# A change to a kernel

A Trainium2 kernel in raw Bass. Each change is traced through the code before it is run; then its result is given, and at the end why.

## The inputs

The reference program's inputs, by name, type and shape:

~~~text
x: float32 [512, 512]
src: int32 [8192]
dst: int32 [8192]
edge_attr_8: float32 [8192, 8]
L0_gnn_Wq: float32 [512, 512]
L0_gnn_bq: float32 [512]
L0_gnn_Wk: float32 [512, 512]
L0_gnn_bk: float32 [512]
L0_gnn_Wv: float32 [512, 512]
L0_gnn_bv: float32 [512]
L0_gnn_Wo: float32 [512, 512]
L0_gnn_bo: float32 [512]
L0_gnn_ln1_g: float32 [512]
L0_gnn_ln1_b: float32 [512]
L0_gnn_ln2_g: float32 [512]
L0_gnn_ln2_b: float32 [512]
L0_gnn_W1: float32 [512, 1024]
L0_gnn_b1: float32 [1024]
L0_gnn_W2: float32 [1024, 512]
L0_gnn_b2: float32 [512]
L1_gnn_W_l: float32 [512, 512]
L1_gnn_b_l: float32 [512]
L1_gnn_W_r: float32 [512, 512]
L1_gnn_gamma: float32 [512]
L1_gnn_beta: float32 [512]
L2_gnn_W1: float32 [512, 1024]
L2_gnn_b1: float32 [1024]
L2_gnn_W2: float32 [1024, 512]
L2_gnn_b2: float32 [512]
L3_gnn_eps: float32 []
L3_gnn_W1: float32 [512, 512]
L3_gnn_b1: float32 [512]
L3_gnn_W2: float32 [512, 512]
L3_gnn_b2: float32 [512]
L3_gnn_gamma: float32 [512]
L3_gnn_beta: float32 [512]
~~~

## The kernel

This version passes the check below. Parts that the changes do not touch are left out, as marked.

~~~python
from collections import namedtuple
from contextlib import ExitStack
import concourse.bass as bass
from concourse import mybir
ALU = mybir.AluOpType
ACT = mybir.ActivationFunctionType
AX = mybir.AxisListType
F32 = mybir.dt.float32
F32R = mybir.dt.float32r
BF16 = mybir.dt.bfloat16
F16 = mybir.dt.float16
I32 = mybir.dt.int32
U32 = mybir.dt.uint32
P = 128
N = 512
D = 512
F = 1024
H = 8
DH = D // H
E = 8192
NT = N // P
FT = F // P
ET = E // P
BS = 16
NB = N // BS
BT = 3
GT = NB * BT
FIRST = 4 * BT
CAP = BT * P
REC_SLOTS = GT * P
FAR = float(1 << 20)
REC = 2 + H
EARLY = ET // 4
LN_EPS = 1e-5
NO_EDGE = -1e30
M_FLOOR = -1e25
W_SHIFT = 60.0
TINY = 1e-37
COLS = {}
# ... lines 40 to 42 left out
N_COLS = sum(t for _, t in COLS.values())
ROWS = ("bv", "bo", "b2_0", "b2_2", "b2_3", "gamma3", "beta3")
Place = namedtuple("Place", ("full", "rounded"))
def gnn_kernel(nc, x, src, dst, bias, eps, cols, rows, wq, wk, wv, wo, w1_0, w2_0,
               wl_t, wr_t, w1_2, w2_2, w1_3t, w2_3t, out):
    ctx = ExitStack()
    with ctx:
        def sb(name, shape, dt=F32):
            return ctx.enter_context(nc.sbuf_tensor(name, shape, dt))
        def sb_rounded(name, shape):
            at = nc.sbuf_base
            assert at % 32 == 0
            return sb(name, shape), nc.alloc_sbuf_tensor_at(name + "_rounded", shape, F32R, offset=at)
        def sem(name):
            return ctx.enter_context(nc.semaphore(name))
        def k_major(w):
            return w.rearrange("(k p) n -> p k n", p=P)
        x_sb = sb("x_sb", [P, NT, D])
        h_sb, h_sb_r = sb_rounded("h_sb", [P, NT, D])
        z_sb, z_sb_r = sb_rounded("z_sb", [P, NT, D])
# ... lines 63 to 82 left out
        iota_n = sb("iota_n", [P, N], F16)
# ... lines 84 to 86 left out
        before = sb("before", [P, P])
# ... lines 88 to 95 left out
        earlier = sb("earlier", [P, NB])
# ... lines 97 to 140 left out
        def both(view, full, rounded):
            return Place(view(full), view(rounded))
        h_at = both(lambda a: a[:, :, :], h_sb, h_sb_r)
        z_at = both(lambda a: a[:, :, :], z_sb, z_sb_r)
        t_at = both(lambda a: a[:, :, :], t_sb, t_sb_r)
        spare_at = both(lambda a: a[:, :, :, :].rearrange("p t h d -> p (t h d)")[:, 0:NT * D].rearrange(
            "p (t n) -> p t n", t=NT), v_sb, v_sb_r)
        t_lo = both(lambda a: a[:, 3, :, :], wslot, wslot_r)
        wide_at = both(lambda a: a[:, :, :], wide, wide_r)
        wide_lo = both(lambda a: a[:, 1:3, :, :].rearrange("p s t n -> p (s t) n"), wslot, wslot_r)
        c1_hi, c1_lo = both(lambda a: a[:, :, :], q_t, q_t_r), both(lambda a: a[:, :, :], k_t, k_t_r)
        c2_hi = both(lambda a: a[:, NT:, :], wide, wide_r)
        c2_lo = both(lambda a: a[:, 0, :, :], wslot, wslot_r)
        def unit(n):
            return both(lambda a: a[:, n * FT:(n + 1) * FT, :], big, big_r)
        weights = {"w1_0": (unit(0), unit(1)), "w2_0": (unit(2), unit(3)), "w_lr": (unit(0), unit(1)),
                   "w1_2": (unit(2), unit(3)), "w2_2": (unit(0), unit(1)), "w_3": (unit(2), unit(3))}
        def colp(name, t):
            a, _ = COLS[name]
            return col[:, a + t:a + t + 1]
        def rowp(name):
            return row_bc[:, ROWS.index(name), :]
        bank = [ctx.enter_context(nc.psum_tensor(f"bank{i}", [P, 512], F32)) for i in range(8)]
        sorted_d = nc.dram_tensor("sorted_records", [GT * P, REC], F32)
        S = {name: sem(name) for name in (
# ... lines 166 to 197 left out
        def _(sp):
            sp.wait_ge(S["empties"], 1)
            def clear():
                sp.dma_start(sorted_d[:, :].rearrange("(p s g) r -> p s (g r)", p=P, s=4),
                             empty.unsqueeze(1).broadcast_to([P, 4, GT * REC // 4])).then_inc(S["cleared"], 16)
# ... lines 203 to 211 left out
            sp.dma_start(wslot[:, 3, :, :], k_major(wo)).then_inc(S["wo_in"], 16)
            sp.wait_ge(S["turned"], NT)
            sp.wait_ge(S["earlier_ready"], 1)
            rounds = sp.value_load(rounds_i[0:1, 0:1], min_val=1, max_val=E // CAP + 1)
            with nc.sync.Fori(0, rounds) as r:
                sp.wait_ge(S["round_built"], r + 1)
                sp.wait_ge(S["scattered"], 16 * ET * r + 16 * ET)
                sp.dma_start(srec.rearrange("p g r -> p (g r)"),
                             sorted_d[:, :].rearrange("(p g) r -> p (g r)", p=P)).then_inc(S["srec_in"], 16)
                sp.wait_ge(S["srec_in"], 16 * r + 16)
                clear()
                sp.wait_ge(S["cleared"], 16 * r + 32)
# ... lines 224 to 229 left out
            sp.wait_ge(S["pv_mm"], H)
            def load(name, matrix, half=None):
                to = weights[name][0].full
                if half is not None:
                    to = to[:, half * NT:(half + 1) * NT, :]
                elif matrix.shape[1] == F:
                    to = to.rearrange("p (k a) n -> p k (a n)", a=2)
                sp.dma_start(to, k_major(matrix)).then_inc(S[name + "_in"], 16)
            load("w1_0", w1_0)
            load("w2_0", w2_0)
            sp.wait_ge(S["ff1_mm"], FT)
            load("w_lr", wl_t, 0)
            load("w_lr", wr_t, 1)
# ... lines 243 to 245 left out
            load("w2_2", w2_2)
            sp.wait_ge(S["gcn1_mm"], FT)
            load("w_3", w1_3t, 0)
            load("w_3", w2_3t, 1)
            for t in range(NT):
                sp.wait_ge(S["out_ready"], t + 1)
                sp.dma_start(out[t * P:(t + 1) * P, :], z_sb[:, t, :]).then_inc(S["out_done"], 16)
            sp.wait_ge(S["out_done"], 16 * NT)
        @block.gpsimd
        def _(pool):
            nc.gpsimd.memset(empty, -1.0).then_inc(S["empties"], 1)
            nc.gpsimd.iota(iota_i[:, :], [[1, N]], base=0, channel_multiplier=0).then_inc(S["pool_order"], 1)
            nc.gpsimd.memset(keep, 1.0).then_inc(S["kept"], 1)
            nc.gpsimd.memset(ident[:, :], 0.0).then_inc(S["pool_order"], 1)
            nc.gpsimd.memset(ones[:, :], 1.0).then_inc(S["pool_order"], 1)
            pool.wait_ge(S["pool_order"], 3)
            nc.gpsimd.affine_select(out=ident[:, :], in_=ident[:, :], compare_op=ALU.not_equal, fill=1.0,
                                    base=0, pattern=[[-1, P]], channel_multiplier=1).then_inc(S["consts"], 1)
            nc.gpsimd.affine_select(out=before[:, :], in_=ones[:, :], compare_op=ALU.is_gt, fill=0.0,
                                    base=0, pattern=[[1, P]], channel_multiplier=-1).then_inc(S["consts"], 1)
            pool.wait_ge(S["bias_top"], 1)
            nc.gpsimd.partition_all_reduce(bmax_all[:, :], bmax[:, :], P,
# ... lines 268 to 273 left out
            with nc.gpsimd.Fori(0, rounds) as r:
# ... lines 275 to 277 left out
                for t in range(ET):
# ... lines 279 to 284 left out
                    ).then_inc(S["scattered"], 16)
                pool.wait_ge(S["srec_in"], 16 * r + 16)
                pool.sem_inc(S["rest_steps"], 1)
                def split(n, ins):
                    ins.then_inc(S["rest_steps"], 1)
                    pool.wait_ge(S["rest_steps"], r * 7 + 2 * n)
                    pool.sem_inc(S["rest_steps"], 1)
# ... lines 292 to 314 left out
            def link(ins):
                order[0] += 1
                ins.then_inc(S["loop_steps"], 1)
                pool.wait_ge(S["loop_steps"], order[0])
            def weight_lo(name, loaded=16):
                lo, hi = weights[name]
                for q in range(4):
                    part = slice(q * FT // 4, (q + 1) * FT // 4)
                    pool.wait_ge(S[name + "_hi"], q + 1)
                    nc.gpsimd.tensor_tensor(lo.rounded[:, part, :], lo.full[:, part, :], hi.rounded[:, part, :].bitcast(F32),
                                            ALU.subtract).then_inc(S[name + "_lo"], 1)
            def split_lo(name, t, whole, hi, ready=None, before=0):
                hi_by, before_hi, lo_by, _ = parts[name]
                if ready:
                    pool.wait_ge(S[ready], before + t + 1)
                pool.wait_ge(S[hi_by], before_hi + t + 1)
                nc.gpsimd.tensor_tensor(whole.rounded[:, t, :], whole.full[:, t, :],
                                        hi.rounded[:, t, :].bitcast(F32), ALU.subtract).then_inc(S[lo_by], 1)
            def c1_parts(row, done):
                for t in range(NT):
                    link(nc.gpsimd.tensor_tensor(c1_lo.full[:, t, :], c1[:, t, :], row[:, :], ALU.mult))
                    link(nc.gpsimd.tensor_scalar(c1_hi.rounded[:, t, :], c1_lo.full[:, t, :], 1.0, None, ALU.mult))
                    nc.gpsimd.tensor_tensor(c1_lo.rounded[:, t, :], c1_lo.full[:, t, :], c1_hi.rounded[:, t, :].bitcast(F32),
                                            ALU.subtract).then_inc(S[done], 1)
            pool.wait_ge(S["eps_in"], 16)
            link(nc.gpsimd.tensor_scalar(gin_c[:, :], gin_c[:, :], 1.0, None, ALU.add))
            link(nc.gpsimd.tensor_scalar(loop_i[:, :], ident[:, :], gin_c[:, 0:1], None, ALU.mult))
            for t in range(NT):
                pool.wait_ge(S["wo_hi"], t + 1)
                nc.gpsimd.tensor_tensor(t_lo.rounded[:, t, :], t_lo.full[:, t, :],
                                        c1_hi.rounded[:, t, :].bitcast(F32), ALU.subtract).then_inc(S["wo_lo"], 1)
            pool.wait_ge(S["c1_ready"], NT)
            for t in range(NT):
# ... lines 348 to 350 left out
            weight_lo("w1_0")
            pool.wait_ge(S["z_ready"], 2 * NT)
            for t in range(NT):
                link(nc.gpsimd.tensor_tensor(h_sb[:, t, :], h_sb[:, t, :], rowp("b2_0"), ALU.add))
                nc.gpsimd.tensor_tensor(h_sb[:, t, :], h_sb[:, t, :], x_sb[:, t, :], ALU.add
                                        ).then_inc(S["base_ready"], 1)
            weight_lo("w2_0")
            pool.wait_ge(S["wo_mm"], NT)
            pool.wait_ge(S["rcnt_ready"], 1)
            c1_parts(rcnt_bc, "mean_c1_ready")
# ... lines 361 to 385 left out
        def _(act):
# ... lines 387 to 392 left out
            def ln_std(n, t):
                act.wait_ge(S["ln_var"], n * NT + t + 1)
                nc.scalar.activation(std[:, t:t + 1], mv[:, t, 1:2], ACT.Sqrt, bias=eps_c[:, 0:1]
                                     ).then_inc(S["ln_std"], 1)
            def twice(name, t, whole, hi, source, function, done, between=None, **kw):
                nc.scalar.activation(hi.rounded[:, t, :], source, function, **kw).then_inc(S[parts[name][0]], 1)
                if between:
                    between()
                nc.scalar.activation(whole.full[:, t, :], source, function, **kw).then_inc(S[done], 1)
            def ln_relu_parts(n, name, whole, hi, done, ahead=False):
                for t in range(NT):
                    if t == 0 or not ahead:
                        ln_std(n, t)
                    act.wait_ge(S["ln_coef"], n * NT + t + 1)
                    twice(name, t, whole, hi, x_sb[:, t, :], ACT.Relu, done,
                          between=(lambda: ln_std(n, t + 1)) if ahead and t < NT - 1 else None,
                          bias=shift[:, t:t + 1], scale=rstd[:, t:t + 1])
            def ln_relu(n, to, done):
                for t in range(NT):
                    ln_std(n, t)
                    act.wait_ge(S["ln_coef"], n * NT + t + 1)
                    nc.scalar.activation(to[:, t, :], x_sb[:, t, :], ACT.Relu, bias=shift[:, t:t + 1],
                                         scale=rstd[:, t:t + 1]).then_inc(S[done], 1)
            def weight_hi(name, q):
                part = slice(q * FT // 4, (q + 1) * FT // 4)
                lo, hi = weights[name]
                nc.scalar.copy(hi.rounded[:, part, :], lo.full[:, part, :]).then_inc(S[name + "_hi"], 1)
            def to_t(done, banks, to=t_sb, gain=None, offset=None):
                for t in range(NT):
                    act.wait_ge(S["turned"], done + t + 1)
                    kw = {}
                    if gain:
                        kw = dict(bias=colp(offset, t), scale=colp(gain, t))
                    nc.scalar.activation(to[:, t, :], bank[banks + t][:, :], ACT.Identity, **kw
                                         ).then_inc(S["t_ready"], 1)
# ... lines 428 to 443 left out
            for t in range(NT):
                act.wait_ge(S["k_mm"], t + 1)
                nc.scalar.activation(k_t[:, t, :], bank[t][:, :], ACT.Identity, bias=colp("bk", t)
                                     ).then_inc(S["k_ready"], 1)
            act.wait_ge(S["earlier_ready"], 1)
            rounds = act.value_load(rounds_i[0:1, 0:1], min_val=1, max_val=E // CAP + 1)
# ... lines 450 to 458 left out
            def exps(h):
                for t in range(NT):
                    act.wait_ge(S["lowered"], h * NT + t + 1)
                    nc.scalar.activation(score[h % 3][:, t, :], score[h % 3][:, t, :], ACT.Exp
                                         ).then_inc(S["e_ready"], 1)
# ... lines 464 to 480 left out
            for t in range(NT):
                nc.scalar.copy(c1_hi.rounded[:, t, :], t_lo.full[:, t, :]).then_inc(S["wo_hi"], 1)
            to_t(NT, 0, c1_lo.full)
            for t in range(NT):
                ln_std(2, t)
                if t == 0:
                    act.wait_ge(S["w1_0_in"], 16)
                    weight_hi("w1_0", 0)
                if t < NT - 1:
                    weight_hi("w1_0", t + 1)
            nc.scalar.activation(dinv_c[:, :], deg[:, :], ACT.Sqrt, bias=1.0).then_inc(S["deg_std"], 1)
            to_t(2 * NT, 0, t_lo.full, "ln2_g", "ln2_b")
            act.wait_ge(S["deg_ready"], 3)
            nc.scalar.activation(dinv_bc[:, :], dinv_bc[:, :], ACT.Sqrt, bias=1.0).then_inc(S["deg_std"], 1)
            for f in range(FT):
                act.wait_ge(S["ff1_mm"], f + 1)
                twice("ff_mid", f, wide_lo, wide_at, bank[(4 + f) % 8][:, :], ACT.Silu, "ff1_ready",
                      bias=colp("b1_0", f))
                if f == 0:
                    act.wait_ge(S["w2_0_in"], 16)
                if f < 4:
                    weight_hi("w2_0", f)
            ln_relu_parts(3, "h1", h_at, z_at, "h_ready")
            for t in range(NT):
                act.wait_ge(S["agg1_mm"], t + 1)
                nc.scalar.copy(wide_lo.full[:, t, :], bank[t][:, :]).then_inc(S["mean_ready"], 1)
            to_t(3 * NT, 4, t_lo.full)
            for t in range(NT):
                act.wait_ge(S["lin1_mm"], t + 1)
                nc.scalar.activation(z_sb[:, t, :], bank[t][:, :], ACT.Identity, bias=colp("b_l", t)
                                     ).then_inc(S["lin1_ready"], 1)
                act.wait_ge(S["bn_var"], t + 1)
                nc.scalar.activation(std[:, t:t + 1], mv[:, t, 1:2], ACT.Sqrt, bias=eps_c[:, 0:1]
                                     ).then_inc(S["bn_std"], 1)
                act.wait_ge(S["bn_coef"], t + 1)
                nc.scalar.activation(bn_t[:, t, :], z_sb[:, t, :], ACT.Relu, bias=shift[:, t:t + 1],
                                     scale=rstd[:, t:t + 1]).then_inc(S["bn_ready"], 1)
            ln_relu_parts(4, "y", z_at, spare_at, "y_ready", ahead=True)
            for t in range(NT):
                act.wait_ge(S["agg2_mm"], t + 1)
                nc.scalar.copy(t_lo.full[:, t, :], bank[t][:, :]).then_inc(S["agg2_ready"], 1)
            for f in range(FT):
                act.wait_ge(S["gcn1_mm"], f + 1)
                twice("gcn_mid", f, wide_lo, wide_at, bank[(4 + f) % 8][:, :], ACT.Relu, "gcn1_ready",
                      bias=colp("b1_2", f))
            for t in range(NT):
                act.wait_ge(S["gcn2_mm"], t + 1)
                twice("gcn_out", t, z_at, spare_at, bank[4 + t][:, :], ACT.Identity, "gcn2_ready",
                      scale=dinv_c[:, t:t + 1])
            ln_relu_parts(5, "h3", h_at, t_at, "h_ready", ahead=True)
            for t in range(NT):
                act.wait_ge(S["agg3_mm"], t + 1)
                nc.scalar.copy(z_sb[:, t, :], bank[4 + t][:, :]).then_inc(S["agg3_ready"], 1)
            for t in range(NT):
                act.wait_ge(S["gin1_mm"], t + 1)
                twice("gin_mid", t, wide_lo, wide_at, bank[t][:, :], ACT.Relu, "gin1_ready", bias=colp("b1_3", t))
            for t in range(NT):
                ln_std(6, t)
        @block.vector
        def _(dve):
            order = [0]
            def link(ins):
                order[0] += 1
                ins.then_inc(S["vector_order"], 1)
                dve.wait_ge(S["vector_order"], order[0])
            def mark(ins):
                order[0] += 1
                ins.then_inc(S["vector_order"], 1)
            def settle():
                dve.wait_ge(S["vector_order"], order[0])
            def split_hi(name, t, whole, hi):
                nc.vector.tensor_copy(hi.rounded[:, t, :], whole.full[:, t, :]).then_inc(S[parts[name][0]], 1)
            def split_lo(name, t, whole, hi, lo=None):
                hi_by, before_hi, lo_by, _ = parts[name]
                dve.wait_ge(S[hi_by], before_hi + t + 1)
                to = whole if lo is None else lo
                nc.vector.tensor_tensor(to.rounded[:, t, :], whole.full[:, t, :], hi.rounded[:, t, :].bitcast(F32),
                                        ALU.subtract).then_inc(S[lo_by], 1)
            def weight_hi(name, loaded=16):
                lo, hi = weights[name]
                dve.wait_ge(S[name + "_in"], loaded)
                for q in range(4):
                    part = slice(q * FT // 4, (q + 1) * FT // 4)
                    nc.vector.tensor_copy(hi.rounded[:, part, :], lo.full[:, part, :]
                                          ).then_inc(S[name + "_hi"], 1)
            def moments(t, source, done):
                link(nc.vector.bn_stats(stats[:, t, :], source[:, t, :]))
                nc.vector.bn_aggr(mv[:, t, :], stats[:, t, :]).then_inc(S[done], 1)
            def ln_coef(n, t, divided=False):
                c = slice(t, t + 1)
                dve.wait_ge(S["ln_std"], n * NT + t + 1)
                link(nc.vector.reciprocal(rstd[:, c], std[:, c]))
                if divided:
                    link(nc.vector.tensor_tensor(rstd[:, c], rstd[:, c], dinv_c[:, c], ALU.mult))
                nc.vector.scalar_tensor_tensor(out=shift[:, c], in0=mv[:, t, 0:1], scalar=-1.0, in1=rstd[:, c],
                                               op0=ALU.mult, op1=ALU.mult).then_inc(S["ln_coef"], 1)
            def ln_plain(n, t, source):
                dve.wait_ge(S["ln_coef"], n * NT + t + 1)
                nc.vector.tensor_scalar(z_sb[:, t, :], source[:, t, :], rstd[:, t:t + 1], shift[:, t:t + 1],
                                        ALU.mult, ALU.add).then_inc(S["z_ready"], 1)
            nc.vector.memset(eps_c[:, :], LN_EPS).then_inc(S["eps_column"], 1)
            mark(nc.vector.memset(v_sb[:, :, :, DH:DH + 1], 1.0))
            dve.wait_ge(S["pool_order"], 1)
            mark(nc.vector.tensor_copy(iota_n[:, :], iota_i[:, :]))
            mark(nc.vector.tensor_copy(iota_b[:, :], iota_i[:, 0:NB]))
            settle()
# ... lines 587 to 612 left out
            def ranks(c):
                n = c.stop - c.start
                link(nc.vector.tensor_tensor(pf[:, :, c], pf[:, :, c],
                                             earlier[:, :].unsqueeze(2).broadcast_to([P, NB, n]), ALU.add))
                link(nc.vector.tensor_tensor(pf[:, :, c], pf[:, :, c], oh[:, :, c], ALU.mult))
                link(nc.vector.tensor_reduce(rank_f[:, c], pf[:, :, c].rearrange("p b t -> p t b"), AX.X, ALU.add))
                link(nc.vector.tensor_single_scalar(rank_f[:, c], rank_f[:, c], -1.0, ALU.add))
            INDEX_STEPS = 8
            def make_rows(base, c, done):
                at = [0]
                def step(ins):
                    at[0] += 1
                    ins.then_inc(S["index_steps"], 1)
                    dve.wait_ge(S["index_steps"], base + at[0])
                if type(base) is not int:
                    dve.wait_ge(S["index_steps"], base)
                near_i, near_f, rank = near_i_all[:, c], near_f_all[:, c], rank_f[:, c]
                step(nc.vector.tensor_scalar(near_i, rank, 0.0, float(CAP - 1), ALU.max, ALU.min))
# ... lines 631 to 638 left out
                nc.vector.scalar_tensor_tensor(out=row_i[:, c], in0=near_f, scalar=FAR, in1=near_i,
                                               op0=ALU.mult, op1=ALU.add).then_inc(S[done], 1)
                nc.vector.tensor_single_scalar(rank, rank, -float(CAP), ALU.add).then_inc(S["index_steps"], 1)
            ranks(slice(0, EARLY))
# ... lines 643 to 678 left out
            with nc.vector.Fori(0, rounds) as r:
                dve.wait_ge(S["srec_in"], 16 * r + 16)
                def split(n, ins):
                    ins.then_inc(S["split_steps"], 1)
                    dve.wait_ge(S["split_steps"], r * 7 + n)
# ... lines 684 to 693 left out
                def two_blocks(i):
                    for u in range(2):
                        for q in range(BT):
                            dve.wait_ge(S["wd_used"], r * GT + i * (2 * BT) + (u * BT + q + 1))
                            nc.vector.tensor_scalar(d_ring[:, u * BT + q, :], iota_n[:, :],
                                                    srec[:, bass.ds(i * (2 * BT) + (u * BT + q), 1), 1], None,
                                                    ALU.is_equal)
                        g = bass.ds(i * (2 * BT) + u * BT, BT)
# ... lines 702 to 722 left out
            def peaks(h):
                s, k = score[h % 3], peak[:, 2 * (h % 2):2 * (h % 2) + 2, :]
                dve.wait_ge(S["score_ready"], h * NT + 2)
                if h >= 2:
                    dve.wait_ge(S["peak_mm"], h - 1)
                nc.vector.tensor_tensor(k[:, 0, :], s[:, 0, :], s[:, 1, :], ALU.max).then_inc(S["peak_steps"], 1)
                dve.wait_ge(S["score_ready"], h * NT + 4)
                nc.vector.tensor_tensor(k[:, 1, :], s[:, 2, :], s[:, 3, :], ALU.max).then_inc(S["peak_steps"], 1)
                dve.wait_ge(S["peak_steps"], 2 * h + 2)
                nc.vector.tensor_tensor(k[:, 0, :], k[:, 0, :], k[:, 1, :], ALU.max).then_inc(S["peaks"], 1)
# ... lines 733 to 745 left out
            def lower(h):
                dve.wait_ge(S["floor_mm"], h + 1)
                for t in range(NT):
                    s = score[h % 3][:, t, :]
                    nc.vector.tensor_tensor(s, s, bank[5][:, :], ALU.subtract).then_inc(S["lowered"], 1)
            def normalise(h):
                dve.wait_ge(S["pv_mm"], h + 1)
                o = bank[6 + h % 2][:, 0:NT * (DH + 1)].rearrange("p (t d) -> p t d", t=NT)
                link(nc.vector.tensor_single_scalar(rsum[:, h % 2, :], o[:, :, DH], TINY, ALU.max))
                link(nc.vector.reciprocal(rsum[:, h % 2, :], rsum[:, h % 2, :]))
                nc.vector.tensor_tensor(z_sb[:, :, h * DH:(h + 1) * DH], o[:, :, 0:DH],
                                        rsum[:, h % 2, :].unsqueeze(2).broadcast_to([P, NT, DH]), ALU.mult
                                        ).then_inc(S["att_ready"], 1)
            for n in range(H + 3):
                if n >= 2 and n - 2 < H:
                    lower(n - 2)
                if n >= 1 and n - 1 < H:
                    diags(n - 1)
                if n < H:
# ... lines 765 to 776 left out
                if n == NT:
                    dve.wait_ge(S["rows_in"], 16 * (len(ROWS) - 1))
                if NT <= n < 2 * NT:
                    mark(nc.vector.tensor_tensor(h_sb[:, n - NT, :], h_sb[:, n - NT, :], rowp("bo"), ALU.add))
            settle()
            for t in range(NT):
                dve.wait_ge(S["t_ready"], NT + t + 1)
                split_hi("att", t, c1_lo, t_at)
                split_lo("att", t, c1_lo, t_at)
            for t in range(NT):
                dve.wait_ge(S["wo_mm"], t + 1)
                link(nc.vector.tensor_tensor(h_sb[:, t, :], bank[4 + t][:, :], h_sb[:, t, :], ALU.add))
                moments(t, h_sb, "ln_var")
                ln_coef(2, t)
                ln_plain(2, t, h_sb)
            for t in range(NT):
                dve.wait_ge(S["t_ready"], 2 * NT + t + 1)
                split_hi("ff_in", t, t_lo, t_at)
                split_lo("ff_in", t, t_lo, t_at)
            dve.wait_ge(S["deg_ready"], 2)
            nc.vector.tensor_single_scalar(rcnt_bc[:, :], dinv_bc[:, :], 1.0, ALU.max).then_inc(S["deg_ready"], 1)
# ... lines 798 to 805 left out
            for t in range(NT):
# ... lines 807 to 811 left out
                dve.wait_ge(S["h_ready"], NT + t + 1)
                split_lo("h1", t, h_at, z_at, spare_at)
                if t == NT - 2:
                    weight_hi("w_lr", 32)
# ... lines 816 to 818 left out
            for t in range(NT):
                dve.wait_ge(S["t_ready"], 3 * NT + t + 1)
                split_hi("h1_t", t, t_lo, t_at)
                split_lo("h1_t", t, t_lo, t_at)
            for t in range(NT):
                mark(nc.vector.tensor_tensor(x_sb[:, t, :], x_sb[:, t, :], h_sb[:, t, :], ALU.add))
            settle()
            weight_hi("w1_2")
            for t in range(NT):
                c = slice(t, t + 1)
                dve.wait_ge(S["lin1_ready"], t + 1)
                moments(t, z_sb, "bn_var")
                dve.wait_ge(S["bn_std"], t + 1)
                link(nc.vector.reciprocal(rstd[:, c], std[:, c]))
# ... lines 833 to 837 left out
            for t in range(NT + 1):
# ... lines 839 to 842 left out
                if t >= 1:
                    ln_coef(4, t - 1, divided=True)
            for t in range(NT):
                dve.wait_ge(S["agg2_ready"], t + 1)
                split_hi("gcn_in", t, t_lo, t_at)
            weight_hi("w2_2")
            for f in range(FT):
                dve.wait_ge(S["gcn1_ready"], f + 1)
                split_lo("gcn_mid", f, wide_lo, wide_at)
            weight_hi("w_3", 32)
            for t in range(NT):
                dve.wait_ge(S["gcn2_ready"], t + 1)
                split_lo("gcn_out", t, z_at, spare_at)
            dve.wait_ge(S["c2_ready"], NT)
            for t in range(NT):
                nc.vector.tensor_copy(c2_hi.rounded[:, t, :], c2[:, t, :]).then_inc(S["c2_hi_ready"], 1)
            for t in range(NT + 1):
                if t < NT:
                    dve.wait_ge(S["agg2b_mm"], t + 1)
                    link(nc.vector.tensor_tensor(h_sb[:, t, :], bank[t][:, :], rowp("b2_2"), ALU.add))
                    link(nc.vector.scalar_tensor_tensor(out=x_sb[:, t, :], in0=h_sb[:, t, :], scalar=0.0,
                                                        in1=x_sb[:, t, :], op0=ALU.max, op1=ALU.add))
                    moments(t, x_sb, "ln_var")
                if t >= 1:
                    ln_coef(5, t - 1)
            for t in range(NT):
                dve.wait_ge(S["agg3_ready"], t + 1)
                split_hi("gin_in", t, z_at, spare_at)
            dve.wait_ge(S["h_ready"], 3 * NT)
            for t in range(NT):
                mark(nc.vector.tensor_tensor(x_sb[:, t, :], x_sb[:, t, :], rowp("beta3"), ALU.add))
            settle()
            for t in range(NT):
                dve.wait_ge(S["gin1_ready"], t + 1)
                split_lo("gin_mid", t, wide_lo, wide_at)
            for t in range(NT):
                c = slice(t, t + 1)
                dve.wait_ge(S["gin2_mm"], t + 1)
                link(nc.vector.tensor_tensor(h_sb[:, t, :], bank[4 + t][:, :], rowp("b2_3"), ALU.add))
                moments(t, h_sb, "ln_var")
                dve.wait_ge(S["ln_var"], 6 * NT + t + 1)
                mark(nc.vector.scalar_tensor_tensor(out=z_sb[:, t, :], in0=h_sb[:, t, :], scalar=mv[:, t, 0:1],
                                                    in1=rowp("gamma3"), op0=ALU.subtract, op1=ALU.mult))
                dve.wait_ge(S["ln_std"], 6 * NT + t + 1)
                link(nc.vector.reciprocal(rstd[:, c], std[:, c]))
                nc.vector.scalar_tensor_tensor(out=z_sb[:, t, :], in0=z_sb[:, t, :], scalar=rstd[:, c],
                                               in1=x_sb[:, t, :], op0=ALU.mult, op1=ALU.add
                                               ).then_inc(S["out_ready"], 1)
        @block.tensor
        def _(pe):
            def tile(ap, t):
                return ap[:, t * P:(t + 1) * P]
            def turn(source, first, done):
                for c in range(NT):
                    for t in range(NT):
                        last = nc.tensor.transpose(tile(bank[first + c], t), tile(source[:, t, :], c), ident[:, :])
                    last.then_inc(S[done], 1)
            def turn_by_row(source, first, ready, base, done):
                for t in range(NT):
                    pe.wait_ge(S[ready], base + t + 1)
                    for c in range(NT):
                        last = nc.tensor.transpose(tile(bank[first + c], t), tile(source[:, t, :], c), ident[:, :])
                        if t == NT - 1:
                            last.then_inc(S[done], 1)
            def halves(hi, lo, n=NT):
                return [(hi.rounded[:, k, :], lo.rounded[:, k, :]) for k in range(n)]
            def reads(name, n=NT):
                hi_by, before_hi, lo_by, before_lo = parts[name]
                return [((S[hi_by], before_hi + k + 1), (S[lo_by], before_lo + k + 1)) for k in range(n)]
            def product_by_row(banks, lhs, rhs, ready, done):
                for k, (a, r) in enumerate(zip(lhs, rhs)):
                    pe.wait_ge(*ready[k][0])
                    for m, b in enumerate(banks):
                        nc.tensor.matmul(bank[b][:, :], tile(a[0], m), r[0], start=(k == 0), stop=False)
                    pe.wait_ge(*ready[k][1])
                    for m, b in enumerate(banks):
                        nc.tensor.matmul(bank[b][:, :], tile(a[0], m), r[1], start=False, stop=False)
                        last = nc.tensor.matmul(bank[b][:, :], tile(a[1], m), r[0], start=False,
                                                stop=(k == len(lhs) - 1))
                        if k == len(lhs) - 1:
                            last.then_inc(S[done], 1)
            def product_in_parts(banks, lhs, rhs, ready, done):
                for m, b in enumerate(banks):
                    for k, (a, r) in enumerate(zip(lhs, rhs)):
                        if ready and m == 0:
                            pe.wait_ge(*ready[k][0])
                        nc.tensor.matmul(bank[b][:, :], tile(a[0], m), r[0], start=(k == 0), stop=False)
                    for k, (a, r) in enumerate(zip(lhs, rhs)):
                        if ready and m == 0:
                            pe.wait_ge(*ready[k][1])
                        nc.tensor.matmul(bank[b][:, :], tile(a[0], m), r[1], start=False, stop=False)
                        last = nc.tensor.matmul(bank[b][:, :], tile(a[1], m), r[0], start=False,
                                                stop=(k == len(lhs) - 1))
                    last.then_inc(S[done], 1)
            def weight(name, n=FT):
                pe.wait_ge(S[name + "_hi"], 4)
                pe.wait_ge(S[name + "_lo"], 4)
                lo, hi = weights[name]
                if n == NT:
                    lo, hi = (Place(*(v.rearrange("p (k a) n -> p k (a n)", a=2) for v in a)) for a in (lo, hi))
                return halves(hi, lo, n)
            def product(banks, lhs, rhs, done, ready=None, base=0):
                for m, b in enumerate(banks):
                    for k, (a, r) in enumerate(zip(lhs, rhs)):
                        if ready and m == 0:
                            pe.wait_ge(S[ready], base + k + 1)
                        last = nc.tensor.matmul(bank[b][:, :], tile(a, m), r, start=(k == 0),
                                                stop=(k == len(lhs) - 1))
                    last.then_inc(S[done], 1)
            def ks(a, n=NT):
                return [a[:, k, :] for k in range(n)]
            lo, hi = (0, 1, 2, 3), (4, 5, 6, 7)
            pe.wait_ge(S["consts"], 2)
            pe.wait_ge(S["edge_sums"], 1)
            tot = prefix.rearrange("p (b t) -> p b t", b=NB)[:, :, ET - 1]
            nc.tensor.matmul(bank[7][:, 0:NB], before[:, :], tot, start=True, stop=True).then_inc(S["edge_bases"], 1)
            nc.tensor.matmul(bank[7][:, NB:2 * NB], ones[:, :], tot, start=True, stop=True
                             ).then_inc(S["edge_bases"], 1)
            turn_by_row(z_sb, 0, "z_ready", 0, "turned")
            pe.wait_ge(S["wq_in"], 16)
            pe.wait_ge(S["earlier_ready"], 1)
            product(hi, ks(wslot[:, 0, :, :]), ks(t_sb), "q_mm", "t_ready")
            pe.wait_ge(S["wk_in"], 16)
            product(lo, ks(wslot[:, 1, :, :]), ks(t_sb), "k_mm")
            pe.wait_ge(S["wv_in"], 16)
            pe.wait_ge(S["q_ready"], NT)
            product(hi, ks(t_sb), ks(wslot[:, 2, :, :]), "v_mm")
            pe.wait_ge(S["v_ready"], NT)
            pe.sem_inc(S["wd_used"], 2 * BT)
            rounds = pe.value_load(rounds_i[0:1, 0:1], min_val=1, max_val=E // CAP + 1)
            with nc.tensor.Fori(0, rounds) as r:
                with nc.tensor.Fori(0, NB // 2) as i:
                    for u in range(2):
                        pe.wait_ge(S["b_out"], r * NB + i * 2 + (u + 1))
                        pe.wait_ge(S["wd_ready"], r * NB + i * 2 + (u + 1))
                        for q in range(BT):
                            slot = u * BT + q
                            for j in range(NT):
                                to = tile(d_ring[:, slot, :], j)
                                for k in range(3):
                                    nc.tensor.matmul(tile(bank[4 + u], j), to, w_ring[:, slot, k, :],
                                                     start=(q == j == k == 0),
                                                     stop=(q == BT - 1 and j == NT - 1 and k == 2))
                                last = nc.tensor.matmul(bank[6 + u][:, j * BS:(j + 1) * BS], to, own_hot[:, bass.ds(i * (2 * BT) + slot, 1), :],
                                                        start=(q == j == 0), stop=False)
                            last.then_inc(S["wd_used"], 1)
                        nc.tensor.matmul(bank[6 + u][:, NT * BS:NT * BS + BS], ident_b[:, :], ident_b[:, 0:BS],
                                         start=False, stop=True).then_inc(S["b_mm"], 1)
            pe.wait_ge(S["b_ready"], rounds * NB + 2)
            turn(c2, 4, "c2_turned")
            def scores(h):
                r = slice((h % 2) * DH, (h % 2 + 1) * DH)
                for t in range(NT):
                    if h == 0:
                        pe.wait_ge(S["no_edge_ready"], t + 1)
                    else:
                        pe.wait_ge(S["score_ready"], (h - 1) * NT + t + 1)
                    b = bank[t][:, :]
                    nc.tensor.matmul(b, ident_b[:, :], no_edge[:, t, :], start=True, stop=False)
                    nc.tensor.matmul(b, k_t[r, h // 2, t * P:(t + 1) * P], q_t[r, h // 2, :], start=False,
                                     stop=True).then_inc(S["st_mm"], 1)
            def peaks_turned(h):
                pe.wait_ge(S["peaks"], h + 1)
                if h == 0:
                    pe.wait_ge(S["c1_ready"], NT)
                if h >= 1:
                    pe.wait_ge(S["diag_ready"], h)
                for t in range(NT):
                    last = nc.tensor.transpose(tile(bank[4], t), tile(peak[:, 2 * (h % 2), :], t), ident[:, :])
                last.then_inc(S["peak_mm"], 1)
            def floor_row(h):
                pe.wait_ge(S["diag_ready"], h + 1)
                if h >= 1:
                    pe.wait_ge(S["lowered"], h * NT)
                nc.tensor.matmul(bank[5][:, :], ones[:, :], diag[:, h % 2, :, :].rearrange("p t c -> p (t c)"),
                                 start=True, stop=True).then_inc(S["floor_mm"], 1)
            def weighted(h):
                pe.wait_ge(S["p_ready"], (h + 1) * NT - (NT // 2 if h == H - 1 else 0))
                if h == H - 1:
                    pe.wait_ge(S["last_p_ready"], NT // 2)
                if h >= 2:
                    pe.wait_ge(S["att_ready"], h - 1)
                for m in range(NT):
                    o = bank[6 + h % 2][:, m * (DH + 1):(m + 1) * (DH + 1)]
                    for t in range(NT):
                        last = nc.tensor.matmul(o, tile(big[:, t * H + h, :], m), v_sb[:, t, h, :],
                                                start=(t == 0), stop=(t == NT - 1))
                last.then_inc(S["pv_mm"], 1)
            for n in range(H + 3):
                if n < H:
                    scores(n)
                if n == H:
                    pe.wait_ge(S["score_ready"], H * NT)
                    for k in range(NT):
                        last = nc.tensor.matmul(bank[0][:, :], ones[:, :], c1[:, k, :], start=(k == 0),
                                                stop=(k == NT - 1))
                    last.then_inc(S["deg_mm"], 1)
                if n >= 1 and n - 1 < H:
                    peaks_turned(n - 1)
                if n >= 3:
                    weighted(n - 3)
                if n >= 1 and n - 1 < H:
                    floor_row(n - 1)
            pe.wait_ge(S["deg_ready"], 2)
            pe.wait_ge(S["att_ready"], H)
            turn(z_sb, 0, "turned")
            pe.wait_ge(S["wo_in"], 16)
            pe.wait_ge(S["wo_hi"], NT)
            pe.wait_ge(S["wo_lo"], NT)
            product_in_parts(hi, halves(t_at, c1_lo), halves(c1_hi, t_lo), reads("att"), "wo_mm")
            turn_by_row(z_sb, 0, "z_ready", NT, "turned")
            product_in_parts(hi + lo, weight("w1_0", NT), halves(t_at, t_lo), reads("ff_in"), "ff1_mm")
            pe.wait_ge(S["ff1_ready"], NT)
            product_in_parts(hi, halves(wide_at, wide_lo, FT), weight("w2_0"), reads("ff_mid", FT), "ff2_mm")
            pe.wait_ge(S["mean_c1_ready"], NT)
            product_by_row(lo, halves(z_at, spare_at), halves(c1_hi, c1_lo), reads("h1"), "agg1_mm")
            pe.wait_ge(S["ln_coef"], 4 * NT)
            turn(h_sb, 4, "turned")
            w_lr = weight("w_lr")
            def back(t):
                pe.wait_ge(S["bn_ready"], t + 1)
                for c in range(NT):
                    last = nc.tensor.transpose(tile(bank[4 + c], t), tile(bn_t[:, t, :], c), ident[:, :])
                    if t == NT - 1:
                        last.then_inc(S["back_mm"], 1)
            for m in range(NT):
                if m == 0:
                    pe.wait_ge(S["mean_ready"], NT)
                product_in_parts([m], [(tile(a, m), tile(b, m)) for a, b in w_lr],
                                 halves(wide_at, wide_lo) + halves(t_at, t_lo),
                                 reads("mean") + reads("h1_t") if m == 0 else None, "lin1_mm")
                if m >= 1:
                    back(m - 1)
            back(NT - 1)
            pe.wait_ge(S["gcn_c1_ready"], NT)
            product_by_row(lo, halves(spare_at, z_at), halves(c1_hi, c1_lo), reads("y"), "agg2_mm")
            product_in_parts(hi + lo, weight("w1_2", NT), halves(t_at, t_lo), reads("gcn_in"), "gcn1_mm")
            pe.wait_ge(S["gcn1_ready"], NT)
            product_in_parts(hi, halves(wide_at, wide_lo, FT), weight("w2_2"), reads("gcn_mid", FT), "gcn2_mm")
            product_in_parts(lo, halves(c1_hi, c1_lo), halves(spare_at, z_at), reads("gcn_out"), "agg2b_mm")
            pe.wait_ge(S["c2_hi_ready"], NT)
            pe.wait_ge(S["c2_ready"], 2 * NT)
            product_by_row(hi, halves(t_at, h_at), halves(c2_hi, c2_lo), reads("h3"), "agg3_mm")
            w_3 = weight("w_3")
            product_in_parts(lo, w_3[:NT], halves(spare_at, z_at), reads("gin_in"), "gin1_mm")
            product_in_parts(hi, halves(wide_at, wide_lo), w_3[NT:], reads("gin_mid"), "gin2_mm")
def kernel(**inputs):
    import numpy as np
    import concourse.bacc as bacc
    from concourse.bass_utils import run_bass_kernel_spmd
    def as_cols(*vectors):
        return np.ascontiguousarray(np.concatenate([np.asarray(v).reshape(-1, P) for v in vectors]).T)
    g = {k: np.asarray(v) for k, v in inputs.items()}
    arrays = {
        "x": g["x"], "src": g["src"], "dst": g["dst"], "edge_bias": g["edge_attr_8"],
        "gin_eps": g["L3_gnn_eps"].reshape(1),
        "cols": as_cols(g["L0_gnn_bq"], g["L0_gnn_bk"], g["L0_gnn_ln1_g"], g["L0_gnn_ln1_b"], g["L0_gnn_ln2_g"],
                        g["L0_gnn_ln2_b"], g["L0_gnn_b1"], g["L1_gnn_b_l"], g["L1_gnn_gamma"], g["L1_gnn_beta"],
                        g["L2_gnn_b1"], g["L3_gnn_b1"]),
        "rows": np.stack([g["L0_gnn_bv"], g["L0_gnn_bo"], g["L0_gnn_b2"], g["L2_gnn_b2"], g["L3_gnn_b2"],
                          g["L3_gnn_gamma"], g["L3_gnn_beta"]]),
        "wq": g["L0_gnn_Wq"], "wk": g["L0_gnn_Wk"], "wv": g["L0_gnn_Wv"], "wo": g["L0_gnn_Wo"],
        "w1_0": g["L0_gnn_W1"], "w2_0": g["L0_gnn_W2"],
        "wl_t": g["L1_gnn_W_l"].T, "wr_t": g["L1_gnn_W_r"].T,
        "w1_2": g["L2_gnn_W1"], "w2_2": g["L2_gnn_W2"],
        "w1_3t": g["L3_gnn_W1"].T, "w2_3t": g["L3_gnn_W2"].T,
    }
    nc = bacc.Bacc("TRN2", target_bir_lowering=False, num_devices=1)
    feeds, args = {}, []
    for name, a in arrays.items():
        a = np.ascontiguousarray(a)
        feeds["in_" + name] = a
        args.append(nc.dram_tensor("in_" + name, a.shape, mybir.dt.from_np(a.dtype), kind="ExternalInput").ap())
    args.append(nc.dram_tensor("out_x", (N, D), F32, kind="ExternalOutput").ap())
    gnn_kernel(nc, *args)
    r = run_bass_kernel_spmd(nc, [feeds], core_ids=[0])
    return r.results[0]["out_x"]
~~~

## The check

Each version is built for the chip and then run in the instruction-level simulator with its race detector on. The run must end, and the outputs must be finite and agree with the reference within bounds. A version can fail by a data race, a semaphore race, a deadlock, NaN or inf, wrong values, a read of memory that it has not written, or a refusal by the build. The simulator fills memory that was never written with NaN and refuses most reads of bytes that still belong to an earlier tile.

## Change 1, to the kernel above

~~~diff
--- before.py
+++ after.py
@@ -897,8 +897,10 @@
                     for t in range(NT):
                         last = nc.tensor.transpose(tile(bank[first + c], t), tile(source[:, t, :], c), ident[:, :])
                     last.then_inc(S[done], 1)
-            def turn_by_row(source, first, ready, base, done):
+            def turn_by_row(source, first, ready, base, done, warm=None):
                 for t in range(NT):
+                    if warm and t == NT - 1:
+                        keep_warm(warm, 10)
                     pe.wait_ge(S[ready], base + t + 1)
                     for c in range(NT):
                         last = nc.tensor.transpose(tile(bank[first + c], t), tile(source[:, t, :], c), ident[:, :])
@@ -921,19 +923,28 @@
                                                 stop=(k == len(lhs) - 1))
                         if k == len(lhs) - 1:
                             last.then_inc(S[done], 1)
-            def product_in_parts(banks, lhs, rhs, ready, done):
-                for m, b in enumerate(banks):
-                    for k, (a, r) in enumerate(zip(lhs, rhs)):
+            def product_in_parts(banks, lhs, rhs, ready, done, group=1):
+                terms = list(zip(lhs, rhs))
+                def highs(m):
+                    for k, (a, r) in enumerate(terms):
                         if ready and m == 0:
                             pe.wait_ge(*ready[k][0])
-                        nc.tensor.matmul(bank[b][:, :], tile(a[0], m), r[0], start=(k == 0), stop=False)
-                    for k, (a, r) in enumerate(zip(lhs, rhs)):
+                        nc.tensor.matmul(bank[banks[m]][:, :], tile(a[0], m), r[0], start=(k == 0), stop=False)
+                for m in range(group):
+                    highs(m)
+                for m, b in enumerate(banks):
+                    if m >= group:
+                        highs(m)
+                    for k, (a, r) in enumerate(terms):
                         if ready and m == 0:
                             pe.wait_ge(*ready[k][1])
                         nc.tensor.matmul(bank[b][:, :], tile(a[0], m), r[1], start=False, stop=False)
                         last = nc.tensor.matmul(bank[b][:, :], tile(a[1], m), r[0], start=False,
-                                                stop=(k == len(lhs) - 1))
+                                                stop=(k == len(terms) - 1))
                     last.then_inc(S[done], 1)
+            def keep_warm(b, n):
+                for _ in range(n):
+                    nc.tensor.matmul(bank[b][:, :], iota_n[:, 0:P], iota_n[:, :], start=True, stop=True)
             def weight(name, n=FT):
                 pe.wait_ge(S[name + "_hi"], 4)
                 pe.wait_ge(S[name + "_lo"], 4)
@@ -969,6 +980,8 @@
             product(hi, ks(t_sb), ks(wslot[:, 2, :, :]), "v_mm")
             pe.wait_ge(S["v_ready"], NT)
             pe.sem_inc(S["wd_used"], 2 * BT)
+            pe.wait_ge(S["srec_in"], 16)
+            keep_warm(0, 8)
             rounds = pe.value_load(rounds_i[0:1, 0:1], min_val=1, max_val=E // CAP + 1)
             with nc.tensor.Fori(0, rounds) as r:
                 with nc.tensor.Fori(0, NB // 2) as i:
@@ -988,6 +1001,7 @@
                             last.then_inc(S["wd_used"], 1)
                         nc.tensor.matmul(bank[6 + u][:, NT * BS:NT * BS + BS], ident_b[:, :], ident_b[:, 0:BS],
                                          start=False, stop=True).then_inc(S["b_mm"], 1)
+            keep_warm(0, 11)
             pe.wait_ge(S["b_ready"], rounds * NB + 2)
             turn(c2, 4, "c2_turned")
             def scores(h):
@@ -1049,9 +1063,9 @@
             pe.wait_ge(S["wo_in"], 16)
             pe.wait_ge(S["wo_hi"], NT)
             pe.wait_ge(S["wo_lo"], NT)
-            product_in_parts(hi, halves(t_at, c1_lo), halves(c1_hi, t_lo), reads("att"), "wo_mm")
-            turn_by_row(z_sb, 0, "z_ready", NT, "turned")
-            product_in_parts(hi + lo, weight("w1_0", NT), halves(t_at, t_lo), reads("ff_in"), "ff1_mm")
+            product_in_parts(hi, halves(t_at, c1_lo), halves(c1_hi, t_lo), reads("att"), "wo_mm", group=NT)
+            turn_by_row(z_sb, 0, "z_ready", NT, "turned", warm=4)
+            product_in_parts(hi + lo, weight("w1_0", NT), halves(t_at, t_lo), reads("ff_in"), "ff1_mm", group=NT)
             pe.wait_ge(S["ff1_ready"], NT)
             product_in_parts(hi, halves(wide_at, wide_lo, FT), weight("w2_0"), reads("ff_mid", FT), "ff2_mm")
             pe.wait_ge(S["mean_c1_ready"], NT)
@@ -1074,9 +1088,10 @@
                 if m >= 1:
                     back(m - 1)
             back(NT - 1)
+            keep_warm(0, 18)
             pe.wait_ge(S["gcn_c1_ready"], NT)
             product_by_row(lo, halves(spare_at, z_at), halves(c1_hi, c1_lo), reads("y"), "agg2_mm")
-            product_in_parts(hi + lo, weight("w1_2", NT), halves(t_at, t_lo), reads("gcn_in"), "gcn1_mm")
+            product_in_parts(hi + lo, weight("w1_2", NT), halves(t_at, t_lo), reads("gcn_in"), "gcn1_mm", group=NT)
             pe.wait_ge(S["gcn1_ready"], NT)
             product_in_parts(hi, halves(wide_at, wide_lo, FT), weight("w2_2"), reads("gcn_mid", FT), "gcn2_mm")
             product_in_parts(lo, halves(c1_hi, c1_lo), halves(spare_at, z_at), reads("gcn_out"), "agg2b_mm")
@@ -1084,7 +1099,7 @@
             pe.wait_ge(S["c2_ready"], 2 * NT)
             product_by_row(hi, halves(t_at, h_at), halves(c2_hi, c2_lo), reads("h3"), "agg3_mm")
             w_3 = weight("w_3")
-            product_in_parts(lo, w_3[:NT], halves(spare_at, z_at), reads("gin_in"), "gin1_mm")
+            product_in_parts(lo, w_3[:NT], halves(spare_at, z_at), reads("gin_in"), "gin1_mm", group=NT)
             product_in_parts(hi, halves(wide_at, wide_lo), w_3[NT:], reads("gin_mid"), "gin2_mm")
 def kernel(**inputs):
     import numpy as np
~~~

### Trace

1. The diff, in order.
   - `turn_by_row` gains `warm=None`. With it, ten dummy matmuls go to bank `warm` before the wait of trip t=3.
   - `product_in_parts` gains `group=1`: the high terms of the first `group` banks are issued before any low term.
   - `keep_warm(b, n)` is new: n matmuls of `iota_n[:, 0:P]` against `iota_n[:, :]` into `bank[b]`, with no increment.
   - Before the rounds loop, PE waits `srec_in >= 16`, then runs `keep_warm(0, 8)`.
   - After the rounds loop comes `keep_warm(0, 11)`.
   - `wo_mm` and `ff1_mm` take `group=NT`, and the transpose between them takes `warm=4`.
   - After `back(NT - 1)` comes `keep_warm(0, 18)`.
   - `gcn1_mm` and `gin1_mm` take `group=NT`.

2. Operands of `keep_warm`. `iota_n` is `[P, N]` F16, so the stationary slice is 128×128, the moving operand is 128×512, and the output is 512 fp32, one whole bank. Both operands share a dtype. The Trainium skill's PSUM page allows one bank per matmul, and this fills exactly one. The largest value is 128·511·511, about 33.4 million, which is finite. Every dummy has `start=True`.
   Who writes `iota_n`? DVE does, with `mark(nc.vector.tensor_copy(iota_n[:, :], iota_i[:, :]))` followed by `settle()`. PE waits `edge_sums` and `earlier_ready` before the first dummy. Their producing lines are left out, but the edge work printed after `settle()` is DVE's. No printed line writes `iota_n` again, so later reads only share it with other reads.

3. The wait `pe.wait_ge(S["srec_in"], 16)`. Could it hang? SP issues the first record load after `turned >= 4`, `earlier_ready`, `round_built >= 1` and `scattered >= 16*ET`. PE gave `turned` and the edge bases earlier. The credit `pe.sem_inc(S["wd_used"], 2 * BT)` stands before the new wait, and DVE's loop itself begins with a wait on `srec_in`. No printed line makes round 0's scatter depend on PE's loop.
   Could other increments satisfy it? SP waits `16 * r + 16` on this same semaphore before the next round, so the second load is issued only after the first has given all 16. Value 16 therefore means load 0 complete, and the monotone count needs no clear.

4. Bank 0 at `keep_warm(0, 8)`. Its last writer is `product(lo, ..., "k_mm")`, and its last reader is ACT: `nc.scalar.activation(k_t[:, t, :], bank[t][:, :], ...)`, giving `k_ready`. Is that read over? PE never waits on `k_ready` anywhere. It has waited `q_ready >= 4`, `v_ready >= 4` and `srec_in >= 16`. The producers of `q_ready`, `v_ready` and `round_built` are left out, and so is any wait on `k_ready`.
   The old first rewrite of bank 0 was `scores(0)`, behind `b_ready` and `no_edge_ready`; the new one is earlier. If the v path or the record path passes through a wait on ACT's k copies, the order holds; otherwise it is a race on bank 0. The printed lines neither close nor break it. In time, the k copies precede a sixteen-matmul v product, its evacuation and the whole scatter. This place stays open.

5. `keep_warm(0, 11)`. The rounds loop writes only `bank[4 + u]` and `bank[6 + u]`, so bank 0 holds only earlier dummies. The next writer is `scores(0)` with `start=True`, in PE program order, and matmuls on PE start and complete in program order. Nothing reads bank 0 between.

6. The `wo` product with four groups. `banks` is 4..7. `highs(0)` waits the four high parts of `att`, `highs(1..3)` wait nothing, then m=0 waits each low part. Banks 5, 6 and 7 are therefore written before the low waits, which is earlier than before. Who read them last? Bank 5: `lower(h)`, and p of head 7 needs `e_ready`, which needs `lowered`. Banks 6 and 7: `normalise`, closed by `pe.wait_ge(S["att_ready"], H)`. Bank 4's turned peaks are read in `diags`, partly left out, but `floor_row` waits `diag_ready` for every head, and bank 4's first write has not moved.
   Four groups are open at once, but each in its own bank. `first_mm` clears only its own bank, so no partial sum loses its bits. Sums still stop at k=3 of the low terms, and `wo_mm` rises once per m, to 4.

7. `warm=4`. Trips t=0..2 wait `z_ready` 5, 6, 7. At t=3 the dummies write bank 4 before the wait for 8. Has DVE read bank 4? `z_ready` = 7 comes from `ln_plain(2, 2, h_sb)`, while the bank 4 read was the `link(...)` add of t=0, whose completion DVE awaited. DVE may then be reading bank 7 for t=3, a different bank. Transposes go to banks 0..3. `ff1` begins bank 4 again with `start=True`. The dummies close on `z_ready`.

8. `ff1` with eight banks. `highs(0..3)` fill banks 4..7, lows for m=0 follow, and m=4 issues `highs(4)` into bank 0. Before any of bank 5..7, `highs(0)` has waited all four `ff_in` highs, which DVE issues after the t=3 read of bank 7 was awaited. Bank 0..3 transposes were read by `to_t(2 * NT, 0, ...)`, and `ff_in` highs need each `t_ready`. `ff1_mm` runs 1..8 in the same m order, matching ACT's `bank[(4 + f) % 8]`.

9. `keep_warm(0, 18)`. Bank 0's reader is ACT's `lin1` copy of t=0, ahead of `bn_ready`. `back(0)` waited `bn_ready >= 1`, so it is done. `agg2` restarts bank 0 with `start=True`.

10. `gcn1`. Banks 4..7 held the `back` transposes, whose DVE reader is partly left out (lines 839 to 842). `y` highs need `ln_coef` of layer 4 up to t=3, and `agg2` waited all four of them before this product. Banks 0..3 are read by ACT for `agg2_ready`, which precedes each `gcn_in` high. The low waits still precede the first `gcn1_mm`, as before, so no new cycle appears.

11. `gin1`. Banks 0..3 were read by DVE's `agg2b` adds, whose `link` precedes `ln_coef(5, t)`. `h3` highs follow all four, and `agg3` has waited them. The highs use `spare_at.rounded`, covered by the `gin_in` high waits; `z_at` lows are still waited for in m=0.

12. Other callers. With `group=1`, `lin1` passes one bank: `highs(0)`, then lows, identical to the old order. The same holds for `ff2`, `gcn2`, `agg2b` and `gin2`. `keep_warm` is defined before the first call with `warm` set. `terms` is a list, so iterating it repeatedly is safe.

13. Weighing. Every regrouping and three of the four dummy bursts close on printed waits. The riskiest new access is `keep_warm(0, 8)` on bank 0 against ACT's k copy. The lines that would order it are left out, and those printed show neither a certain race nor a hang. The forecast is a pass, with a bank 0 data race as the main alternative.

Verdict before the run: it passes the check (chance of passing: 69 in 100).

### Result

The version failed with a data race.

~~~text
PsumBankConflict: PSUM bank conflict (core 0): PE WRITE(bank0) and the earlier Activation READ(bank0) both use PSUM bank 0, partitions 0-31, and nothing orders them: the earlier instruction is Activation instruction #28 and engine PE is only synchronized with Activation instructions through #27.
Prior Instruction I-618 : ACT Activation wait:S[k_mm]>=1 out=[dt.float32@k_t_set:[[2048, 128], [1, 512]]] in=[dt.float32@bank0_set:[[512, 128], [1, 512]], dt.float32@col_set+4:[[56, 128], [1, 1]], 1, 0] func=ActivationFunctionType.Identity  update:S[k_ready]++1
Current Instruction I-2376 :  PE Matmult wait:S[srec_in]>=16 out=[dt.float32@bank0_set:[[512, 128], [1, 512]]] in=[dt.float16@iota_n_set:[[512, 128], [1, 512]], dt.float16@iota_n_set:[[512, 128], [1, 128]]] start_tensor_calc=True stop_tensor_calc=True tile_size=(128, 128) tile_position=(0, 0) 
~~~

## Trying a fix

Step 4 found this. I-2376, behind `srec_in >= 16`, is the first dummy of `keep_warm(0, 8)`. I-618, Activation #28, is the t=0 k copy reading bank 0; PE is synchronized only through #27. A wait on `k_ready`, which that copy increments, is missing.

~~~diff
--- before.py
+++ after.py
@@ -981,4 +981,5 @@
             pe.wait_ge(S["v_ready"], NT)
             pe.sem_inc(S["wd_used"], 2 * BT)
+            pe.wait_ge(S["k_ready"], NT)
             pe.wait_ge(S["srec_in"], 16)
             keep_warm(0, 8)
~~~

The four k copies wait only on `k_mm`, which PE has already issued, and raise `k_ready` to NT, so the new wait orders every bank 0 read before the dummies and adds no cycle. The later bursts close on `z_ready` and `bn_ready`. What remains is a fault this one hid: a left-out reader of a bank, or a left-out reuse of the bytes of `iota_n`. A pass is likely. Chance of passing: 88 in 100.

The patched version passed the check.

The run confirms that the wait on `k_ready` removes the conflict and that no second fault shows in the simulator; the patched version was not run on a chip. The patch cures the fault. `k_ready >= 1` would already cover bank 0, so at most the overlap of the dummies with the other three copies is given up. "The later bursts close on `z_ready` and `bn_ready`" leaves out `keep_warm(0, 11)`, which PE program order covers.

## Why change 1 failed

The deciding rule comes from the message, and the Trainium skill's PSUM page agrees: a TensorE write to a bank × quadrant that ScalarE reads must be ordered after that read. Before the change PE next rewrote bank 0 in `scores(0)`, behind `b_ready` and `no_edge_ready`, which likely ordered ACT's copies. On a chip an overlap raises `PSUM_COLLISION`, and a write before the copy loses k; no printed wait excludes either.

The trace in hindsight. Step 4 found the place and the missing wait ("PE never waits on `k_ready` anywhere"), then leaned on "In time, the k copies precede a sixteen-matmul v product". Elapsed time orders nothing, and that claim is itself unsupported: PE waits `q_ready`, not `k_ready`, before the v product, and no printed wait puts the scatter after the k copies. Step 4 left the place open, yet step 13 forecast a pass because the printed lines showed no certain race.

The printed code pointed further. `bv` is in `ROWS`, a bias along the free dimension, whereas ACT's printed `bias=` operands are one column per partition or the constant 1.0, and Pool cannot read PSUM; so DVE likely makes `v_ready`. The q copies precede the k copies if ACT follows PE's order. `srec_in` follows `scattered`, whose edge records likely need no k.

Step 2 also miscounts: the stationary slice `iota_n[:, 0:P]` stops at 127, so the largest sum is 128·127·511 = 8,306,816, not about 33.4 million. It stays finite, so nothing changes. Step 13's "Every regrouping" closing "on printed waits" is too strong: steps 6 and 10 themselves name readers that are partly left out. The patched version passed with all the regroupings and bursts in place.

To carry over. When dummy matmuls are put into a PSUM bank earlier than its next real use, find the last accesses of that bank by each other engine and require for each a wait that covers that access, directly or through a chain; do not accept elapsed time instead.
